# A change to a kernel

A Trainium2 kernel in raw Bass. Each change is traced through the code before it is run; then its result is given, and at the end why.

## The inputs

From the reference program:

~~~python
kernel_name = 'mk_prb_d1_jaxref_r8_d59b60'
_drawn_inputs = setup_inputs
def setup_inputs(seed: int=0):
    np.random.seed(seed)
    _w = jnp.asarray
    def _L0_attn_setup():
        import jax, jax.numpy as jnp
        import numpy as np
        N_HEADS = 16
        ROPE_BASE = 10000.0
        def _rope_tables(seq_len, d_head, dtype):
            inv_freq = 1.0 / ROPE_BASE ** (jnp.arange(0, d_head, 2, dtype=jnp.float32) / d_head)
            t = jnp.arange(seq_len, dtype=jnp.float32)
            freqs = t[:, None] * inv_freq[None, :]
            return (jnp.cos(freqs).astype(dtype), jnp.sin(freqs).astype(dtype))
        def _apply_rope(x, cos, sin):
            half = x.shape[-1] // 2
            x1, x2 = (x[..., :half], x[..., half:])
            return jnp.concatenate([x1 * cos - x2 * sin, x2 * cos + x1 * sin], axis=-1)
        key = jax.random.key(seed)
        k1, k2, k3 = jax.random.split(key, 3)
        d_model = 128
        x = jax.random.normal(k1, (2, 256, d_model), dtype=jnp.float32)
        w_qkv = jax.random.normal(k2, (d_model, 3 * d_model), dtype=jnp.float32) * d_model ** (-0.5)
        w_out = jax.random.normal(k3, (d_model, d_model), dtype=jnp.float32) * d_model ** (-0.5)
        return {'x': x, 'w_qkv': w_qkv, 'w_out': w_out}
    _L0_attn_in = _L0_attn_setup()
    def _L0_ffn_setup():
        import jax, jax.numpy as jnp
        import numpy as np
        D_MODEL = 128
        D_FF = 512
        NUM_EXPERTS = 8
        B, N = (16, 128)
        key = jax.random.key(seed)
        ks = jax.random.split(key, 7)
        s_in = 1.0 / np.sqrt(D_MODEL)
        s_ff = 1.0 / np.sqrt(D_FF)
        return {'x': jax.random.normal(ks[0], (B, N, D_MODEL), dtype=jnp.float32), 'Wr': jax.random.uniform(ks[1], (D_MODEL, NUM_EXPERTS), jnp.float32, -s_in, s_in), 'br': jax.random.uniform(ks[2], (NUM_EXPERTS,), jnp.float32, -s_in, s_in), 'W1': jax.random.uniform(ks[3], (NUM_EXPERTS, D_MODEL, D_FF), jnp.float32, -s_in, s_in), 'b1': jax.random.uniform(ks[4], (NUM_EXPERTS, D_FF), jnp.float32, -s_in, s_in), 'W2': jax.random.uniform(ks[5], (NUM_EXPERTS, D_FF, D_MODEL), jnp.float32, -s_ff, s_ff), 'b2': jax.random.uniform(ks[6], (NUM_EXPERTS, D_MODEL), jnp.float32, -s_ff, s_ff)}
    _L0_ffn_in = _L0_ffn_setup()
    _d = {'L0_attn_x': _L0_attn_in['x'], 'L0_attn_w_qkv': _L0_attn_in['w_qkv'], 'L0_attn_w_out': _L0_attn_in['w_out'], 'L0_ffn_Wr': _L0_ffn_in['Wr'], 'L0_ffn_br': _L0_ffn_in['br'], 'L0_ffn_W1': _L0_ffn_in['W1'], 'L0_ffn_b1': _L0_ffn_in['b1'], 'L0_ffn_W2': _L0_ffn_in['W2'], 'L0_ffn_b2': _L0_ffn_in['b2']}
    _x0 = _d['L0_attn_x']
    _d['L0_attn_x'] = jax.random.normal(jax.random.fold_in(jax.random.key(seed), 1), (16, 512, 128), dtype=_x0.dtype)
    del _x0
    return _d
def setup_inputs(seed=0):
    import zlib
    import numpy as np
    out = dict(_drawn_inputs(seed))
    spreads = {}
    factors = {'L0_ffn_b1': 3.023}
    for name, (base, spread) in spreads.items():
        noise = np.random.default_rng([zlib.crc32(name.encode()), seed]).standard_normal(out[name].shape)
        drawn = base * np.exp(spread * noise) if base else spread * noise
        out[name] = jnp.asarray(drawn.astype(out[name].dtype))
    for name, factor in factors.items():
        out[name] = (out[name] * factor).astype(out[name].dtype)
    return out
~~~

## The kernel

This version passes the check below. Parts that the changes do not touch are left out, as marked.

~~~python
import concourse.bass as bass
from concourse import mybir
from contextlib import ExitStack
def layernorm_attention_moe_kernel(
    nc: bass.Bass,
    x: bass.AP,
    w_qkv: bass.AP,
    w_out: bass.AP,
    Wr: bass.AP,
    br: bass.AP,
    W1: bass.AP,
    b1: bass.AP,
# ... lines 13 to 24 left out
):
# ... lines 26 to 32 left out
    B, S, D = x.shape
    E, _, F = W1.shape
    H = 16
    DH = D // H
    SCALE = float(DH) ** -0.5
    EPS = 1e-5
    TT = S // 128
    FC = F // 128
    KB = 64
    NBLK = S // KB
    PH = 4
    SLOTS = 18
    BANK = 512
# ... lines 46 to 58 left out
    GROUP_OPS = [1, 2, 2, 2, 1]
    N_MASK = 2 * 2 * sum(GROUP_OPS)
    def masked_after(half, group):
        return half * N_MASK // 2 + 2 * sum(GROUP_OPS[:group + 1])
# ... lines 63 to 70 stand in the diff
    N_PV = 2 * len(PV_PARTS)
    def row(b, off):
        return 2 * b[0] + (b[1] + off) if isinstance(b, tuple) else b + off
    def at(n_per_row, b, off, j):
        if isinstance(b, tuple):
            return b[0] * (2 * n_per_row) + ((b[1] + off) * n_per_row + j + 1)
# ... lines 77 to 84 stand in the diff
        return dram[half, 0:3 * DH, :].rearrange("(c d) (s n) -> d s c n", c=3, n=S)\
            .rearrange("d s c n -> (d s) c n")
    x_v = x.rearrange("b (t p) d -> b p t d", p=128)
    out_v = out.rearrange("b (t p) d -> b p t d", p=128)
    ctx = ExitStack()
    with ctx:
        def sb(name, shape, dt):
            return ctx.enter_context(nc.sbuf_tensor(name, shape, dt))
        def sem(name):
            return ctx.enter_context(nc.semaphore(name))
# ... lines 95 to 98 left out
        x_in = sb("x_in", [128, TT, D], fp32)
        x_res = sb("x_res", [128, TT, D], fp32)
        out_sb = sb("out_sb", [128, TT, D], fp32)
        xnT = [sb(f"xnT{i}", [128, S], fp32) for i in range(2)]
        x_sum = sb("x_sum", [128, 1], fp32)
        x_mean = sb("x_mean", [128, 1], fp32)
# ... lines 105 to 115 left out
        m_parts = sb("m_parts", [64, 2, 3, KB], bf16)
        pv_sb = sb("pv_sb", [128, 2, S], fp32)
        numer = sb("numer", [128, S], fp32)
# ... lines 119 to 124 stand in the diff
        w2_sb = [sb(f"w2_sb{i}", [128, FC, D], fp32) for i in range(2)]
        b1_sb = [sb(f"b1_sb{i}", [128, FC], fp32) for i in range(2)]
        b2_sb = [sb(f"b2_sb{i}", [128, D], fp32) for i in range(2)]
        wqkv_sb = sb("wqkv_sb", [128, 3 * D], fp32)
        w_rope_hi = sb("w_rope_hi", [128, 4, D], fp32r)
        w_rope_lo = sb("w_rope_lo", [128, 4, D], fp32r)
        xnT_hi = [sb(f"xnT_hi{i}", [128, S], fp32r) for i in range(2)]
        xnT_lo = [sb(f"xnT_lo{i}", [128, S], fp32r) for i in range(2)]
        w_out_sb = sb("w_out_sb", [128, D], fp32)
        wr_sb = sb("wr_sb", [128, E], fp32)
# ... lines 135 to 137 left out
        route_idx = sb("route_idx", [1, 8], u32)
        ident = sb("ident", [128, 128], fp32)
# ... lines 140 to 142 left out
        scores_ps = [ctx.enter_context(nc.psum_tensor(f"scores_ps{i}", [128, 2 * BANK], fp32)) for i in range(2)]
        max_ps = ctx.enter_context(nc.psum_tensor("max_ps", [128, 2 * BANK], fp32))
        pv_ps = ctx.enter_context(nc.psum_tensor("pv_ps", [128, BANK], fp32))
        misc_ps = ctx.enter_context(nc.psum_tensor("misc_ps", [128, BANK], fp32))
        table_loaded = sem("table_loaded")
        ident_loaded = sem("ident_loaded")
        const_loaded = sem("const_loaded")
# ... lines 150 to 154 left out
        res_loaded = sem("res_loaded")
# ... lines 156 to 159 left out
        xn_done = sem("xn_done")
        xnT_ps_done = sem("xnT_ps_done")
        xnT_done = sem("xnT_done")
        hi_done = sem("hi_done")
        lo_done = sem("lo_done")
        w1_hi_done = sem("w1_hi_done")
        w1_lo_done = sem("w1_lo_done")
        mean_done = sem("mean_done")
        route_ps_done = sem("route_ps_done")
        route_done = sem("route_done")
        top_done = sem("top_done")
        expert_done = sem("expert_done")
        expert_loaded = sem("expert_loaded")
        proj_done = sem("proj_done")
        rope_done = sem("rope_done")
# ... lines 175 to 178 left out
        part2_done = sem("part2_done")
# ... lines 180 to 185 left out
        m_split = sem("m_split")
# ... lines 187 to 191 left out
        v_done = sem("v_done")
        pv_done = sem("pv_done")
        pv_copied = sem("pv_copied")
        pv_written = sem("pv_written")
# ... lines 196 to 199 left out
        residual_done = sem("residual_done")
        out_done = sem("out_done")
        ffn1_done = sem("ffn1_done")
        relu_done = sem("relu_done")
        ffn2_done = sem("ffn2_done")
# ... lines 205 to 211 stand in the diff
                step(b, b % 2, lambda off, b=b: 0 <= b + off < B)
            with eng.Fori(0, (B - 4) // 2) as i:
                step((i, 1), 1, lambda off: True)
                step((i, 2), 0, lambda off: True)
            for b in range(B - 3, B + 1):
                step(b, b % 2, lambda off, b=b: 0 <= b + off < B)
        @block.sync
        def _(sp):
            sp.dma_start(x_in[:, :, :], x_v[0, :, :, :]).then_inc(x_loaded, 16)
            sp.dma_start(ident[:, :], ident_dram).then_inc(ident_loaded, 16)
            sp.dma_start(wqkv_sb[:, :], w_qkv).then_inc(const_loaded, 16)
            sp.dma_start(wr_sb[:, :], Wr).then_inc(const_loaded, 16)
            sp.dma_start(br_sb[:, :], br.rearrange("(a e) -> a e", a=1)).then_inc(const_loaded, 16)
            sp.dma_start(cosT[:, :], cos_dram).then_inc(const_loaded, 16)
# ... lines 226 to 236 left out
            def write_parts(b, qk):
                split = value(sp, at(2, b, 2, qk))
# ... lines 239 to 245 left out
            def load_stack(b, off, half, par, last_use):
                free, written = value(sp, last_use), value(sp, at(32, b, off, 31))
                if later(free):
                    sp.wait_ge(scores_done, free)
                sp.wait_ge(parts_written[half], written)
                cols = slice(half * HALF_COLS, (half + 1) * HALF_COLS)
                for g in range(2):
                    q, k = (dram[half, 0:3 * DH, g * HALF_COLS:(g + 1) * HALF_COLS].rearrange("(c d) n -> d c n", c=3)
                            for dram in (q_parts_dram, k_parts_dram))
                    for q_part, row, n in RUNS:
                        to = slice(ROW_GROUP * g + row, ROW_GROUP * g + row + n * DH)
                        sp.dma_start(k_stack[par][to, cols], k[:, 0:n, :]).then_inc(stack_loaded[half], 16)
                        sp.dma_start(q_stack[par][to, cols],
                                     q[:, q_part:q_part + 1, :].to_broadcast([DH, n, HALF_COLS]))\
                          .then_inc(stack_loaded[half], 16)
            def load_m_rows(b, off, half, par):
                sp.wait_ge(m_split, at(8, b, off, 4 * half + 3))
                for part in range(3):
                    for r in range(2):
                        col = half * HALF_COLS + 2 * S * r
                        sp.dma_start(q_stack[par][M_ROW + part:128:ROW_GROUP, col:col + 2 * S]
                                     .rearrange("g (a q) -> g a q", q=KB), m_parts[32 * r:32 * r + 32, half, part, :])\
                          .then_inc(m_rows_loaded[half], 16)
            def write_pv(half):
                sp.dma_start(pv_dram[128 * half:128 * half + 128, :], pv_sb[:, half, :]).then_inc(pv_written, 16)
            def gather(b, off):
                sp.wait_ge(pv_written, at(32, b, off, 31))
# ... lines 273 to 315 stand in the diff
                        sp.wait_ge(attn_done, first)
                    sp.wait_ge(pv_copied, second)
                    write_pv(0)
# ... lines 319 to 328 stand in the diff
        def _(pool):
            pool.memset(minus_half[:, :], -0.5).then_inc(half_ready, 1)
            pool.wait_ge(half_ready, 1)
            def fill_pads():
                pads = [(0, 8, 0.0), (64, 0, 0.0), (0, 16, 1.0), (64, 16, 0.0), (0, 24, 0.0), (64, 24, 1.0)]
                pool.wait_ge(rstd_done, 1)
                for n in range(12):
                    first, col, fill = pads[n % 6]
                    if later(v := n):
                        pool.wait_ge(pad_ready, v)
                    pool.memset(v_pad[n // 6][first:first + 64, :, :, col:col + 8], fill).then_inc(pad_ready, 1)
                pool.wait_ge(pad_ready, 12)
# ... lines 341 to 347 left out
            def mask_group(b, half, group):
# ... lines 349 to 362 left out
                pool.wait_ge(const_loaded, CONSTS)
                pool.wait_ge(masked, both)
            def rotate(b, qk):
                pool.wait_ge(rope_done, at(4, b, 2, 2 * qk + 1))
                pool.tensor_tensor(rope_a[:, qk, :], rope_a[:, qk, :], rope_b[:, qk, :], ALU.add)\
                    .then_inc(rotated, 1)
            def rest(b, qk):
                pool.wait_ge(part0_done, at(2, b, 2, qk))
                pool.tensor_tensor(rope_b[:, qk, :], rope_a[:, qk, :], parts[:, qk, 0, :], ALU.subtract)\
                    .then_inc(rest_done, 1)
            def last_part(b, qk):
                pool.wait_ge(part1_done, at(2, b, 2, qk))
                pool.tensor_tensor(parts[:, qk, 2, :], rope_b[:, qk, :], parts[:, qk, 1, :], ALU.subtract)\
# ... lines 376 to 416 stand in the diff
            act.wait_ge(half_ready, 1)
            nc.scalar.activation(x_sum[:, :], minus_half[:, 0:1], ACT.Exp).then_inc(table_loaded, 1)
            act.wait_ge(table_loaded, 1)
            def exp(b, k):
                act.wait_ge(scores_done, at(SLOTS, b, 0, k))
                last = k % 9 // 2
                if later(v := at(N_PV, b, 0, last) if k >= 9 else at(N_PV, b, -1, 5 + last)):
                    act.wait_ge(pv_done, v)
                nc.scalar.activation(probs[:, k % 9, :], scores_ps[k % 2][:, :], ACT.Exp, scale=SCALE)\
                  .then_inc(exp_done, 1)
            def copy_pv(b, off, half):
                act.wait_ge(pv_done, at(N_PV, b, off, 5 * half + 4))
                nc.scalar.activation(pv_sb[:, half, :], pv_ps[:, :], ACT.Copy).then_inc(pv_copied, 1)
            def relu(b, par, c):
                act.wait_ge(ffn1_done, at(FC, b, 1, c))
                nc.scalar.activation(hT[:, c, :], misc_ps[:, :], ACT.Relu, bias=b1_sb[1 - par][:, c:c + 1])\
                  .then_inc(relu_done, 1)
            def part(b, qk, i):
                src = rope_a if i == 0 else rope_b
                act.wait_ge(rotated if i == 0 else rest_done, at(2, b, 2, qk))
                if i == 0 and qk == 0:
                    for half in range(2):
                        if later(v := at(32, b, 1, 31)):
                            act.wait_ge(parts_written[half], v)
                nc.scalar.activation(parts[:, qk, i, :], src[:, qk, :], ACT.Copy)\
                  .then_inc(part0_done if i == 0 else part1_done, 1)
            def step(b, par, has):
# ... lines 444 to 463 stand in the diff
                        for r in range(2):
                            nc.scalar.activation(
# ... lines 466 to 483 stand in the diff
            pe.wait_ge(ident_loaded, 16)
            def slot_cols(half, r, pp):
                return half * HALF_COLS + (2 * r + pp) * S
            def scores(b, par, k):
                half, chunk = k // 9, k % 9
                freed, loaded = value(pe, at(SLOTS, b, 0, k - 2)), value(pe, at(M_LOADS, b, 0, M_LOADS - 1))
                pe.wait_ge(ident_loaded, 16)
                if chunk == 0:
                    pe.wait_ge(m_rows_loaded[half], loaded)
# ... lines 493 to 496 left out
                for pp, j, col in pieces(chunk):
                    for g in range(2):
                        heads = slice(ROW_GROUP * g, ROW_GROUP * g + ROWS)
                        for r in range(2):
                            c = slot_cols(half, r, pp)
                            last = nc.tensor.matmul(
# ... lines 503 to 506 left out
            def max_scores(b, par, k):
                half, chunk = k // 9, k % 9
                freed, loaded = value(pe, at(SLOTS, b, 1, k - 1)), value(pe, at(LOADS, b, 1, LOADS - 1))
# ... lines 510 to 539 left out
            def pv(b, off, par, half, i):
# ... lines 541 to 545 left out
                for j in PV_PARTS[i]:
                    for p in range(PH):
                        ch, col = PLACE[p % 2, j]
                        col += BANK * (p // 2)
                        last = nc.tensor.matmul(pv_ps[32 * p:32 * p + 32, KB * j:S],
# ... lines 551 to 553 left out
                last.then_inc(pv_done, 1)
            def transpose_max(b, off, half):
                pe.wait_ge(row_max_done, at(16, b, off, 8 * half + 7))
                for r in range(2):
                    last = nc.tensor.matmul(misc_ps[32 * r:32 * r + 32, 0:KB],
                                            row_max[:, half, :, :].rearrange("q p i -> q (p i)"),
                                            ident[:, KB * r:KB * r + KB], start=True, stop=True)
                last.then_inc(maxT_done, 1)
            def split_product(ps, w_hi, w_lo, par):
# ... lines 563 to 608 stand in the diff
                                misc_ps[64 * r:64 * r + 64, KB * j:KB * j + KB],
                                xnT[1 - par][:, KB * j:KB * j + KB],
# ... lines 611 to 633 stand in the diff
                        pe.wait_ge(out_done, at(1, b, -2, 0))
                    pe.wait_ge(attn_done, at(1, b, -1, 0))
                    for t in range(TT):
# ... lines 637 to 654 stand in the diff
                        scores(b, par, k)
                    if has(1):
                        max_scores(b, par, k)
                    if k in PV_SLOT and has(PV_SLOT[k][0]):
                        off, half, i = PV_SLOT[k]
# ... lines 660 to 663 left out
        def _(dve):
            def order_weights():
                w_rope = hT[:, :, 0:D]
                dve.wait_ge(const_loaded, CONSTS)
                for qk in range(2):
                    for half in range(2):
                        src = wqkv_sb[:, qk * D + 64 * half:qk * D + 64 * half + 64]\
                            .rearrange("k (h d) -> k d h", d=DH)
                        plain, swapped = (w_rope[:, 2 * qk + i, 64 * half:64 * half + 64]
                                          .rearrange("k (d h) -> k d h", d=DH) for i in range(2))
                        nc.vector.tensor_copy(plain, src).then_inc(w_ready, 1)
                        nc.vector.tensor_copy(swapped[:, 0:4, :], src[:, 4:8, :]).then_inc(w_ready, 1)
                        nc.vector.tensor_copy(swapped[:, 4:8, :], src[:, 0:4, :]).then_inc(w_ready, 1)
                dve.wait_ge(w_ready, 12)
                nc.vector.tensor_copy(w_rope_hi[:, :, :], w_rope).then_inc(w_ready, 1)
                dve.wait_ge(w_ready, 13)
                nc.vector.tensor_tensor(w_rope_lo[:, :, :], w_rope, w_rope_hi[:, :, :], ALU.subtract)\
                  .then_inc(w_ready, 1)
# ... lines 682 to 696 left out
            def split_max(b, off, half):
# ... lines 698 to 700 left out
                dve.wait_ge(maxT_done, at(2, b, off, half))
                nc.vector.tensor_scalar(m_parts[:, half, 0, :], mT, -1.0, None, ALU.mult).then_inc(m_split, 1)
                dve.wait_ge(m_split, at(8, b, off, 4 * half))
                nc.vector.scalar_tensor_tensor(out=m_rest[:, :], in0=mT, scalar=-1.0, in1=m_parts[:, half, 0, :],
                                               op0=ALU.mult, op1=ALU.subtract).then_inc(m_split, 1)
                dve.wait_ge(m_split, at(8, b, off, 4 * half + 1))
                nc.vector.tensor_copy(m_parts[:, half, 1, :], m_rest[:, :]).then_inc(m_split, 1)
# ... lines 708 to 719 stand in the diff
                k, k_rest = rope_a[:, 1, :], rope_b[:, 1, :]
                dve.wait_ge(rope_done, 4)
                dve.wait_ge(rotated, 1)
                nc.vector.tensor_tensor(k, k, k_rest, ALU.add).then_inc(rotated, 1)
                dve.wait_ge(part0_done, 2)
                dve.wait_ge(rest_done, 1)
                nc.vector.tensor_tensor(k_rest, k, parts[:, 1, 0, :], ALU.subtract).then_inc(rest_done, 1)
                dve.wait_ge(part1_done, 2)
                dve.wait_ge(part2_done, 1)
# ... lines 729 to 742 stand in the diff
                    dve.wait_ge(expert_loaded, v)
                nc.vector.max_index(route_idx[:, :], route_max[:, :], route[:, :]).then_inc(expert_done, 1)
            def reciprocals(b, quarter):
# ... lines 746 to 749 left out
            def normalise(b):
                dve.wait_ge(recip_done, at(4, b, -1, 3))
                nc.vector.tensor_tensor(numer[:, :], numer[:, :], denom[:, :], ALU.mult).then_inc(attn_done, 1)
            def ln_stats(b):
                dve.wait_ge(x_loaded, at(16, b, 3, 15))
                for t in range(TT):
                    nc.vector.bn_stats(stats[:, t, :], x_in[:, t, :]).then_inc(stats_done, 1)
                for t in range(TT):
                    done = value(dve, at(TT, b, 3, t))
                    dve.wait_ge(x_loaded, 16)
                    dve.wait_ge(stats_done, done)
                    nc.vector.bn_aggr(mean_var[:, t, :], stats[:, t, :]).then_inc(aggr_done, 1)
                dve.wait_ge(aggr_done, at(TT, b, 3, TT - 1))
                nc.vector.tensor_scalar(var_eps[:, :], mean_var[:, :, 1], EPS, None, ALU.add).then_inc(var_done, 1)
            def ln_apply(b):
                dve.wait_ge(rstd_done, at(1, b, 3, 0))
                for t in range(TT):
                    nc.vector.tensor_scalar(x_in[:, t, :], x_in[:, t, :], mean_var[:, t, 0:1], rstd[:, t:t + 1],
                                            ALU.subtract, ALU.mult).then_inc(xn_done, 1)
            def step(b, par, has):
# ... lines 770 to 817 stand in the diff
_OUTS = [((16, 512, 128), 'float32')]
def _constants():
    import numpy as np
    from concourse import mybir
    bf16 = mybir.dt.np(mybir.dt.bfloat16)
    S, DH, KB, MASKED = 512, 8, 64, -1e30
    ident = np.eye(128, dtype=np.float32)
# ... lines 825 to 858 left out
~~~

## The check

Each version is built for the chip and then run in the instruction-level simulator with its race detector on. The run must end, and the outputs must be finite and agree with the reference within bounds. A version can fail by a data race, a semaphore race, a deadlock, NaN or inf, wrong values, a read of memory that it has not written, or a refusal by the build. The simulator fills memory that was never written with NaN and refuses most reads of bytes that still belong to an earlier tile.

## Change 1, to the kernel above

~~~diff
--- before.py
+++ after.py
@@ -63,8 +63,9 @@
     PV_PARTS = [[0], [1, 7], [2, 6], [3, 5], [4]]
     PV_SLOT = {5: (0, 0, 0), 6: (0, 0, 1), 8: (0, 0, 2), 10: (0, 0, 3), 12: (0, 0, 4),
                14: (0, 1, 0), 15: (0, 1, 1), 17: (0, 1, 2), 1: (-1, 1, 3), 3: (-1, 1, 4)}
-    RECIP_SLOTS = [7, 8, 9, 10]
-    FFN_SLOTS = [8, 9, 10, 12]
+    RECIP_SLOTS = [7, 8, 10, 10]
+    FFN_SLOTS = [5, 6, 7, 8]
+    FFN2_SLOTS = {9: [0], 10: [1, 2], 11: [3]}
     LOADS = 16 * 2 * 2 * len(RUNS)
     M_LOADS = 16 * 2 * 3
     CONSTS = 15 * 16
@@ -77,8 +78,10 @@
         return min((b + off) * n_per_row + j + 1, B * n_per_row)
     def later(value):
         return not isinstance(value, int) or value > 0
-    def proj_slot(b, i):
-        return (1, 2, 2, 2)[i] if b == -2 else 3 + i
+    def projections(b, k):
+        if k == 17:
+            return [(3, i) for i in range(4)] if b == -3 else [(3, 0)]
+        return [(2, k + 1)] if k <= 2 and b != -2 else []
     def value(eng, v):
         return v if isinstance(v, int) else eng.to_reg(v)
     def parts_view(dram, half):
@@ -119,6 +122,7 @@
         denom = sb("denom", [128, S], fp32)
         hT = sb("hT", [128, FC, S], fp32)
         ffn = [sb(f"ffn{i}", [128, TT, D], fp32) for i in range(2)]
+        resid = sb("resid", [128, TT, D], fp32)
         w1_sb = sb("w1_sb", [128, F], fp32)
         w1_hi = sb("w1_hi", [128, F], fp32r)
         w1_lo = sb("w1_lo", [128, F], fp32r)
@@ -205,7 +209,7 @@
         ffn_done = sem("ffn_done")
         stored = sem("stored")
         def proj_bank(b, i):
-            return scores_ps[i // 2][:, BANK * (i % 2):BANK * (i % 2) + BANK] if b == -2 else misc_ps[:, :]
+            return scores_ps[i // 2][:, BANK * (i % 2):BANK * (i % 2) + BANK] if b == -3 else misc_ps[:, :]
         block = ctx.enter_context(nc.Block())
         def rows(eng, step):
             for b in range(-3, 1):
@@ -273,43 +277,47 @@
                 src = pv_dram.rearrange("(a e r) n -> e a r n", e=2, r=16)
                 for e, dst in enumerate((numer, denom)):
                     sp.dma_start(dst[:, :], src[e]).then_inc(gathered, 16)
+            def load_experts(b, par):
+                first, second = value(sp, at(1, b, 1, 0)), value(sp, at(1, b, 3, 0))
+                split = value(sp, at(1, b, 2, 0)) if b != -3 else None
+                sp.wait_ge(const_loaded, CONSTS)
+                if later(first):
+                    sp.wait_ge(ffn_done, first)
+                sp.wait_ge(expert_done, second)
+                if split is not None:
+                    sp.wait_ge(w1_lo_done, split)
+                e = sp.value_load(route_idx[0:1, 0:1], min_val=0, max_val=E - 1)
+                sp.dma_start(w1_sb[:, :], W1[e, :, :]).then_inc(expert_loaded, 16)
+                sp.dma_start(w2_sb[1 - par][:, :, :], W2[e, :, :].rearrange("(c p) d -> p c d", p=128))\
+                  .then_inc(expert_loaded, 16)
+                with nc.allow_non_contiguous_dma(reason="a bias value per partition"):
+                    sp.dma_start(b1_sb[1 - par][:, :], b1[e, :].rearrange("(c p) -> p c", p=128))\
+                      .then_inc(expert_loaded, 16)
+                    sp.dma_start(b2_sb[1 - par][:, :], b2[e, :].unsqueeze(0).to_broadcast([128, D]))\
+                      .then_inc(expert_loaded, 16)
             def step(b, par, has):
-                if has(1):
-                    load_stack(b, 1, 1, 1 - par, at(SLOTS, b, -1, 17))
                 if has(3) and b != -3:
                     sp.wait_ge(xnT_ps_done, at(1, b, 2, 0))
                     sp.dma_start(x_in[:, :, :], x_v[row(b, 3), :, :, :]).then_inc(x_loaded, 16)
+                if has(1):
+                    load_stack(b, 1, 1, 1 - par, at(SLOTS, b, -1, 17))
+                if has(-1):
+                    sp.wait_ge(pv_copied, at(2, b, -1, 1))
+                    write_pv(1)
                 if has(0):
                     load_m_rows(b, 0, 1, par)
                 if has(-1):
-                    sp.wait_ge(pv_copied, at(2, b, -1, 1))
-                    write_pv(1)
                     gather(b, -1)
-                if has(2):
-                    first, second = value(sp, at(1, b, 0, 0)), value(sp, at(1, b, 2, 0))
-                    split = value(sp, at(1, b, 1, 0)) if b != -2 else None
-                    sp.wait_ge(const_loaded, CONSTS)
-                    if later(first):
-                        sp.wait_ge(ffn_done, first)
-                    sp.wait_ge(expert_done, second)
-                    if split is not None:
-                        sp.wait_ge(w1_lo_done, split)
-                    e = sp.value_load(route_idx[0:1, 0:1], min_val=0, max_val=E - 1)
-                    sp.dma_start(w1_sb[:, :], W1[e, :, :]).then_inc(expert_loaded, 16)
-                    sp.dma_start(w2_sb[par][:, :, :], W2[e, :, :].rearrange("(c p) d -> p c d", p=128))\
-                      .then_inc(expert_loaded, 16)
-                    with nc.allow_non_contiguous_dma(reason="a bias value per partition"):
-                        sp.dma_start(b1_sb[par][:, :], b1[e, :].rearrange("(c p) -> p c", p=128))\
-                          .then_inc(expert_loaded, 16)
-                        sp.dma_start(b2_sb[par][:, :], b2[e, :].unsqueeze(0).to_broadcast([128, D]))\
-                          .then_inc(expert_loaded, 16)
                 if has(2):
                     for qk in range(2):
                         write_parts(b, qk)
+                    load_stack(b, 2, 0, par, at(SLOTS, b, 0, 8))
+                if has(0):
+                    if later(v := at(1, b, -1, 0)):
+                        sp.wait_ge(residual_done, v)
+                    sp.dma_start(x_res[:, :, :], x_v[row(b, 0), :, :, :]).then_inc(res_loaded, 16)
                 if has(1):
                     load_m_rows(b, 1, 0, 1 - par)
-                if has(2):
-                    load_stack(b, 2, 0, par, at(SLOTS, b, 0, 8))
                 if has(0):
                     first, second = value(sp, at(1, b, -1, 0)), value(sp, at(2, b, 0, 0))
                     if later(first):
@@ -319,10 +327,8 @@
                 if has(-1):
                     sp.wait_ge(out_done, at(1, b, -1, 0))
                     sp.dma_start(out_v[row(b, -1), :, :, :], out_sb[:, :, :]).then_inc(stored, 16)
-                if has(0):
-                    if later(v := at(16, b, -1, 15)):
-                        sp.wait_ge(stored, v)
-                    sp.dma_start(x_res[:, :, :], x_v[row(b, 0), :, :, :]).then_inc(res_loaded, 16)
+                if has(3):
+                    load_experts(b, par)
             rows(sp, step)
             sp.wait_ge(stored, 16 * B)
         @block.gpsimd
@@ -376,41 +382,44 @@
                     .then_inc(part2_done, 1)
             def step(b, par, has):
                 for k in range(SLOTS):
-                    if k == 2 and has(2):
-                        pool.wait_ge(hi_done, at(1, b, 2, 0))
-                        pool.tensor_tensor(xnT_lo[par][:, :], xnT[par][:, :], xnT_hi[par][:, :], ALU.subtract)\
-                            .then_inc(lo_done, 1)
+                    if k == 1 and has(2):
+                        rotate(b, 0)
+                    if k == 3 and has(2):
+                        rest(b, 0)
+                        if b != -2:
+                            rotate(b, 1)
                     if k == 4 and has(-1):
                         added, loaded = value(pool, at(1, b, -1, 0)), value(pool, at(16, b, -1, 15))
+                        taken = value(pool, at(1, b, -2, 0))
                         pool.wait_ge(const_loaded, CONSTS)
                         pool.wait_ge(ffn_done, added)
                         pool.wait_ge(res_loaded, loaded)
-                        ffn_sum = ffn[1 - par][:, :, :]
-                        pool.tensor_tensor(ffn_sum, ffn_sum, x_res[:, :, :], ALU.add).then_inc(residual_done, 1)
+                        if later(taken):
+                            pool.wait_ge(out_done, taken)
+                        pool.tensor_tensor(resid[:, :, :], ffn[1 - par][:, :, :], x_res[:, :, :], ALU.add)\
+                            .then_inc(residual_done, 1)
                     if k == 5 and has(2):
-                        rotate(b, 0)
-                    if k == 7 and has(2):
-                        rest(b, 0)
-                        if b != -2:
-                            rotate(b, 1)
-                    if k == 9 and has(2):
                         last_part(b, 0)
                         if b != -2:
                             rest(b, 1)
-                    if k == 11 and has(2) and b != -2:
-                        last_part(b, 1)
-                    if k == 14 and has(3):
+                    if k == 6 and has(3):
                         pool.wait_ge(var_done, at(1, b, 3, 0))
                         pool.tensor_tensor(rstd[:, :], var_eps[:, :], minus_half[:, :], ALU.pow)\
                             .then_inc(rstd_done, 1)
-                    if k == 15 and has(2):
+                    if k == 7 and has(2) and b != -2:
+                        last_part(b, 1)
+                    if k == 11 and has(2):
                         pool.wait_ge(w1_hi_done, at(1, b, 2, 0))
                         pool.tensor_tensor(w1_lo[:, :], w1_sb[:, :], w1_hi[:, :], ALU.subtract)\
                             .then_inc(w1_lo_done, 1)
+                    if k == 16 and has(3):
+                        pool.wait_ge(hi_done, at(1, b, 3, 0))
+                        pool.tensor_tensor(xnT_lo[1 - par][:, :], xnT[1 - par][:, :], xnT_hi[1 - par][:, :],
+                                           ALU.subtract).then_inc(lo_done, 1)
                     if k in GROUP_SLOT and has(0):
                         mask_group(b, *GROUP_SLOT[k])
-                if b == -3:
-                    fill_pads()
+                    if k == 7 and b == -3:
+                        fill_pads()
             rows(pool, step)
         @block.scalar
         def _(act):
@@ -444,20 +453,11 @@
                 for k in range(SLOTS):
                     if has(0):
                         exp(b, k)
-                    if k == 0 and has(2):
-                        if later(v := at(1, b, 1, 0)):
-                            act.wait_ge(mean_done, v)
-                        act.wait_ge(xnT_ps_done, at(1, b, 2, 0))
-                        nc.scalar.activation(xnT[par][:, :], misc_ps[:, :], ACT.Identity, accum_out=x_sum[:, :])\
-                          .then_inc(xnT_done, 1)
-                    if k == 1 and has(2):
-                        act.wait_ge(xnT_done, at(1, b, 2, 0))
-                        nc.scalar.activation(xnT_hi[par][:, :], xnT[par][:, :], ACT.Copy).then_inc(hi_done, 1)
+                    if k == 2 and has(2):
+                        part(b, 0, 0)
                     if k == 3 and has(-1):
                         copy_pv(b, -1, 1)
-                    if k == 6 and has(2):
-                        part(b, 0, 0)
-                    if k == 7 and has(1):
+                    if k == 3 and has(1):
                         if b == -1:
                             act.wait_ge(pad_ready, 12)
                         act.wait_ge(v_ps_done, at(1, b, 1, 0))
@@ -466,18 +466,27 @@
                                 v_pad[1 - par][64 * r:64 * r + 64, :, :, 8 * r:8 * r + 8],
                                 misc_ps[64 * r:64 * r + 64, :].rearrange("k (j p d) -> k j p d", j=NBLK, d=DH),
                                 ACT.Copy).then_inc(v_done, 1)
-                    if k == 8 and has(2):
+                    if k == 4 and has(2):
                         part(b, 0, 1)
                         part(b, 1, 0)
                     if k in FFN_SLOTS and has(1):
                         relu(b, par, FFN_SLOTS.index(k))
+                    if k == 6 and has(2):
+                        part(b, 1, 1)
                     if k == 10 and has(2):
-                        part(b, 1, 1)
+                        act.wait_ge(expert_loaded, at(64, b, 2, 63))
+                        nc.scalar.activation(w1_hi[:, :], w1_sb[:, :], ACT.Copy).then_inc(w1_hi_done, 1)
                     if k == 12 and has(0):
                         copy_pv(b, 0, 0)
-                    if k == 14 and has(2):
-                        act.wait_ge(expert_loaded, at(64, b, 2, 63))
-                        nc.scalar.activation(w1_hi[:, :], w1_sb[:, :], ACT.Copy).then_inc(w1_hi_done, 1)
+                    if k == 14 and has(3):
+                        if later(v := at(1, b, 2, 0)):
+                            act.wait_ge(mean_done, v)
+                        act.wait_ge(xnT_ps_done, at(1, b, 3, 0))
+                        nc.scalar.activation(xnT[1 - par][:, :], misc_ps[:, :], ACT.Identity, accum_out=x_sum[:, :])\
+                          .then_inc(xnT_done, 1)
+                    if k == 15 and has(3):
+                        act.wait_ge(xnT_done, at(1, b, 3, 0))
+                        nc.scalar.activation(xnT_hi[1 - par][:, :], xnT[1 - par][:, :], ACT.Copy).then_inc(hi_done, 1)
             rows(act, step)
         @block.tensor
         def _(pe):
@@ -563,46 +572,25 @@
                 nc.tensor.matmul(ps, w_hi, xnT_hi[par][:, :], start=True, stop=False)
                 nc.tensor.matmul(ps, w_hi, xnT_lo[par][:, :], start=False, stop=False)
                 return nc.tensor.matmul(ps, w_lo, xnT_hi[par][:, :], start=False, stop=True)
-            def project(b, par, i, has):
+            def project(b, off, par, i):
                 if i == 0:
-                    pe.wait_ge(lo_done, at(1, b, 2, 0))
-                    if b == -2:
+                    pe.wait_ge(lo_done, at(1, b, off, 0))
+                    if b == -3:
                         pe.wait_ge(w_ready, 14)
                     else:
-                        pe.wait_ge(route_done, at(1, b, 2, 0))
-                elif b != -2:
-                    pe.wait_ge(rope_done, at(4, b, 2, i - 1))
+                        pe.wait_ge(route_done, at(1, b, off, 0))
+                elif b != -3:
+                    pe.wait_ge(rope_done, at(4, b, off, i - 1))
                 split_product(proj_bank(b, i), w_rope_hi[:, i, :], w_rope_lo[:, i, :], par).then_inc(proj_done, 1)
             def misc(b, par, k, has):
-                if k == 0 and has(2):
-                    if later(v := at(1, b, 0, 0)):
-                        pe.wait_ge(ffn_done, v)
-                    pe.wait_ge(xn_done, at(TT, b, 2, TT - 1))
-                    for t in range(TT):
-                        last = nc.tensor.transpose(misc_ps[:, 128 * t:128 * t + 128], x_in[:, t, :], ident[:, :])
-                    last.then_inc(xnT_ps_done, 1)
-                if k == 1 and has(0):
-                    pe.wait_ge(xnT_done if has(2) else ffn_done, at(1, b, 2 if has(2) else 0, 0))
-                    transpose_max(b, 0, 1)
-                if k == 2 and b == -2:
-                    pe.wait_ge(const_loaded, CONSTS)
-                if k == 2 and has(2):
-                    if later(v := at(8, b, 0, 5)):
-                        pe.wait_ge(m_split, v)
-                    else:
-                        pe.wait_ge(xnT_done, at(1, b, 2, 0))
-                    pe.wait_ge(mean_done, at(1, b, 2, 0))
-                    nc.tensor.matmul(misc_ps[0:1, 0:E], x_mean[:, :], wr_sb[:, :], start=True, stop=True)\
-                      .then_inc(route_ps_done, 1)
-                if has(2):
-                    for i in range(4):
-                        if proj_slot(b, i) == k:
-                            project(b, par, i, has)
-                if k == 7 and has(1):
+                for off, i in projections(b, k):
+                    if has(off):
+                        project(b, off, par if off == 2 else 1 - par, i)
+                if k == 3 and has(1):
                     if has(2):
                         pe.wait_ge(rope_done, at(4, b, 2, 3))
-                    elif later(v := at(8, b, 0, 5)):
-                        pe.wait_ge(m_split, v)
+                    elif later(v := at(1, b, -2, 0)):
+                        pe.wait_ge(out_done, v)
                     for j in range(NBLK):
                         for r in range(2):
                             last = nc.tensor.matmul(
@@ -611,23 +599,40 @@
                                 wqkv_sb[:, 2 * D:3 * D].rearrange("k (h r c) -> k h r c", r=2, c=2 * DH)[:, :, r, :],
                                 start=True, stop=True)
                     last.then_inc(v_ps_done, 1)
+                if k == 4 and has(0):
+                    if has(1):
+                        pe.wait_ge(v_done, at(2, b, 1, 1))
+                    else:
+                        pe.wait_ge(out_done, at(1, b, -2, 0))
+                    transpose_max(b, 0, 1)
                 if k in FFN_SLOTS and has(1):
                     c = FFN_SLOTS.index(k)
                     if c == 0:
-                        pe.wait_ge(v_done, at(2, b, 1, 1))
+                        if has(0):
+                            pe.wait_ge(m_split, at(8, b, 0, 5))
+                        else:
+                            pe.wait_ge(v_done, at(2, b, 1, 1))
                         pe.wait_ge(w1_lo_done, at(1, b, 1, 0))
-                    if c in (1, 2):
+                    else:
                         pe.wait_ge(relu_done, at(FC, b, 1, c - 1))
-                    if c == 3:
-                        pe.wait_ge(m_split, at(8, b, 1, 1))
                     split_product(misc_ps[:, :], w1_hi[:, 128 * c:128 * c + 128], w1_lo[:, 128 * c:128 * c + 128],
                                   1 - par).then_inc(ffn1_done, 1)
-                if k == 11 and has(1):
-                    pe.wait_ge(relu_done, at(FC, b, 1, 2))
+                if k in FFN2_SLOTS and has(1):
+                    if k == 9:
+                        pe.wait_ge(relu_done, at(FC, b, 1, FC - 1))
+                    for t in FFN2_SLOTS[k]:
+                        for c in range(FC):
+                            last = nc.tensor.matmul(misc_ps[:, 128 * t:128 * t + 128],
+                                                    hT[:, c, 128 * t:128 * t + 128], w2_sb[1 - par][:, c, :],
+                                                    start=(c == 0), stop=(c == FC - 1))
+                    if k == 11:
+                        last.then_inc(ffn2_done, 1)
+                if k == 12 and has(1):
+                    pe.wait_ge(ffn_done, at(1, b, 1, 0))
                     transpose_max(b, 1, 0)
                 if k == 13 and has(-1):
                     if has(1):
-                        pe.wait_ge(relu_done, at(FC, b, 1, FC - 1))
+                        pe.wait_ge(m_split, at(8, b, 1, 1))
                     elif has(0):
                         pe.wait_ge(m_split, at(8, b, 0, 5))
                     else:
@@ -637,18 +642,23 @@
                         last = nc.tensor.matmul(misc_ps[:, 128 * t:128 * t + 128], numer[:, 128 * t:128 * t + 128],
                                                 w_out_sb[:, :], start=True, stop=True)
                     last.then_inc(proj_out_done, 1)
-                if k in (15, 16, 17) and has(1):
-                    if k == 15:
-                        pe.wait_ge(relu_done, at(FC, b, 1, FC - 1))
-                        if has(-1):
-                            pe.wait_ge(out_done, at(1, b, -1, 0))
-                    for t in {15: [0], 16: [1, 2], 17: [3]}[k]:
-                        for c in range(FC):
-                            last = nc.tensor.matmul(misc_ps[:, 128 * t:128 * t + 128],
-                                                    hT[:, c, 128 * t:128 * t + 128], w2_sb[1 - par][:, c, :],
-                                                    start=(c == 0), stop=(c == FC - 1))
-                    if k == 17:
-                        last.then_inc(ffn2_done, 1)
+                if k == 14 and has(3):
+                    if has(-1):
+                        pe.wait_ge(out_done, at(1, b, -1, 0))
+                    elif has(1):
+                        pe.wait_ge(m_split, at(8, b, 1, 1))
+                    elif has(2):
+                        pe.wait_ge(route_done, at(1, b, 2, 0))
+                    pe.wait_ge(xn_done, at(TT, b, 3, TT - 1))
+                    for t in range(TT):
+                        last = nc.tensor.transpose(misc_ps[:, 128 * t:128 * t + 128], x_in[:, t, :], ident[:, :])
+                    last.then_inc(xnT_ps_done, 1)
+                if k == 15 and has(3):
+                    if b == -3:
+                        pe.wait_ge(const_loaded, CONSTS)
+                    pe.wait_ge(mean_done, at(1, b, 3, 0))
+                    nc.tensor.matmul(misc_ps[0:1, 0:E], x_mean[:, :], wr_sb[:, :], start=True, stop=True)\
+                      .then_inc(route_ps_done, 1)
             def step(b, par, has):
                 for k in range(SLOTS):
                     if has(0):
@@ -708,12 +718,11 @@
                 dve.wait_ge(m_split, at(8, b, off, 4 * half + 2))
                 nc.vector.tensor_tensor(m_parts[:, half, 2, :], m_rest[:, :], m_parts[:, half, 1, :],
                                         ALU.subtract).then_inc(m_split, 1)
-            def rope(b, i):
-                dve.wait_ge(proj_done, at(4, b, 2, i))
+            def rope(b, off, i):
+                dve.wait_ge(proj_done, at(4, b, off, i))
                 dst, table = ((rope_a, cosT), (rope_b, sinT))[i % 2]
-                if i % 2:
-                    if later(v := at(2, b, 1, i // 2)):
-                        dve.wait_ge(part2_done, v)
+                if later(v := at(2, b, off - 1, i // 2)):
+                    dve.wait_ge(part2_done, v)
                 nc.vector.tensor_tensor(dst[:, i // 2, :], proj_bank(b, i), table[:, :], ALU.mult)\
                   .then_inc(rope_done, 1)
             def first_k_parts():
@@ -729,14 +738,14 @@
                 nc.vector.tensor_tensor(parts[:, 1, 2, :], k_rest, parts[:, 1, 1, :], ALU.subtract)\
                   .then_inc(part2_done, 1)
             def router(b):
-                dve.wait_ge(route_ps_done, at(1, b, 2, 0))
+                dve.wait_ge(route_ps_done, at(1, b, 3, 0))
                 nc.vector.tensor_tensor(route[:, :], misc_ps[0:1, 0:E], br_sb[:, :], ALU.add)\
                   .then_inc(route_done, 1)
-                done = value(dve, at(1, b, 2, 0))
+                done = value(dve, at(1, b, 3, 0))
                 dve.wait_ge(const_loaded, CONSTS)
                 dve.wait_ge(route_done, done)
                 nc.vector.max(route_max[:, :], route[:, :]).then_inc(top_done, 1)
-                loaded = value(dve, at(64, b, 1, 63))
+                loaded = value(dve, at(64, b, 2, 63))
                 dve.wait_ge(const_loaded, CONSTS)
                 dve.wait_ge(top_done, done)
                 if later(v := loaded):
@@ -770,48 +779,50 @@
                 for k in range(SLOTS):
                     if has(1):
                         block_maxima(b, k)
-                    if k == 0 and has(0):
+                    for off, i in projections(b, k):
+                        if has(off):
+                            rope(b, off, i)
+                    if k == 3 and has(0):
                         row_maxima(b, 0, 1)
-                    if k == 1 and has(2):
-                        dve.wait_ge(xnT_done, at(1, b, 2, 0))
-                        nc.vector.tensor_scalar(x_mean[:, :], x_sum[:, :], 1.0 / S, None, ALU.mult)\
-                          .then_inc(mean_done, 1)
-                    if k == 1 and has(0):
+                    if k == 4 and has(0):
                         split_max(b, 0, 1)
-                    if k == 2 and has(2):
-                        router(b)
-                    if has(2):
-                        for i in range(4):
-                            if proj_slot(b, i) == k:
-                                rope(b, i)
-                    if k == 8 and b == -2:
+                    if k == 4 and b == -2:
                         first_k_parts()
+                    if k == 5 and has(3):
+                        ln_stats(b)
+                    if k == 6 and has(3):
+                        ln_apply(b)
+                    if k == 6 and b == -3:
+                        order_weights()
                     if has(-1):
                         for quarter in [n for n in range(4) if RECIP_SLOTS[n] == k]:
                             reciprocals(b, quarter)
                     if k == 9 and has(1):
                         row_maxima(b, 1, 0)
                     if k == 11 and has(1):
+                        dve.wait_ge(ffn2_done, at(1, b, 1, 0))
+                        if later(v := at(1, b, -1, 0)):
+                            dve.wait_ge(residual_done, v)
+                        nc.vector.tensor_tensor(ffn[1 - par][:, :, :],
+                                                misc_ps[:, :].rearrange("p (t d) -> p t d", d=D),
+                                                b2_sb[1 - par][:, :].unsqueeze(1).to_broadcast([128, TT, D]),
+                                                ALU.add).then_inc(ffn_done, 1)
+                    if k == 12 and has(1):
                         split_max(b, 1, 0)
                     if k == 12 and has(-1):
                         normalise(b)
                     if k == 13 and has(-1):
                         dve.wait_ge(proj_out_done, at(1, b, -1, 0))
                         dve.wait_ge(residual_done, at(1, b, -1, 0))
+                        if later(v := at(16, b, -2, 15)):
+                            dve.wait_ge(stored, v)
                         nc.vector.tensor_tensor(out_sb[:, :, :], misc_ps[:, :].rearrange("p (t d) -> p t d", d=D),
-                                                ffn[1 - par][:, :, :], ALU.add).then_inc(out_done, 1)
-                    if k == 14 and has(3):
-                        ln_stats(b)
+                                                resid[:, :, :], ALU.add).then_inc(out_done, 1)
                     if k == 15 and has(3):
-                        ln_apply(b)
-                    if k == 15 and b == -3:
-                        order_weights()
-                    if k == 17 and has(1):
-                        dve.wait_ge(ffn2_done, at(1, b, 1, 0))
-                        nc.vector.tensor_tensor(ffn[1 - par][:, :, :],
-                                                misc_ps[:, :].rearrange("p (t d) -> p t d", d=D),
-                                                b2_sb[1 - par][:, :].unsqueeze(1).to_broadcast([128, TT, D]),
-                                                ALU.add).then_inc(ffn_done, 1)
+                        dve.wait_ge(xnT_done, at(1, b, 3, 0))
+                        nc.vector.tensor_scalar(x_mean[:, :], x_sum[:, :], 1.0 / S, None, ALU.mult)\
+                          .then_inc(mean_done, 1)
+                        router(b)
             rows(dve, step)
 _INS = ['L0_attn_x', 'L0_attn_w_qkv', 'L0_attn_w_out', 'L0_ffn_Wr', 'L0_ffn_br', 'L0_ffn_W1', 'L0_ffn_b1',
         'L0_ffn_W2', 'L0_ffn_b2']
~~~

### Trace

1. Hunks in order.
 - Tables: `RECIP_SLOTS`, `FFN_SLOTS` = 5..8, new `FFN2_SLOTS`. `projections` replaces `proj_slot`.
 - New SBUF buffer `resid`, 2048 bytes per partition. `proj_bank` now tests `b == -3`.
 - sync: `load_experts` works on row b+3 and ends the step. `write_pv(1)`, `load_stack(b,2,0)` and the `x_res` load move; the latter waits on `residual_done`.
 - gpsimd: rotate/rest/last_part at 1, 3, 5, 7; residual into `resid`; rstd at 6; w1_lo at 11; xnT_lo at 16 for row b+3; pads at 7.
 - scalar: parts at 2, 4, 6; v copy at 3; w1_hi at 10; xnT and hi at 14 and 15 for row b+3.
 - tensor: new `misc_ps` sequence.
 - vector: `rope` takes `off`; router, layernorm and `ffn` add move; the `out_sb` write waits on `stored`.

2. Are all four projections of each row made once? At b=-3, k=17 gives (3,0)..(3,3), row 0. At b=-2, k=0..2 give nothing and k=17 gives row 1, i=0. At b=-1, k=0,1,2 give row 1, i=1,2,3. In the loop (i,1), k=17 gives row 2i+4, i=0. At b=12, k=17 starts row 15; at b=13, k=0..2 finish it and `has(3)` is false. The `rope_done` count for row 1, i=0 is 5, and `at(4,-1,2,0)` is 5. Each projection is made once, with matching counts.

3. Parity: row b+3 and row b+1 both have parity 1-par, and `project(b, off, par if off == 2 else 1 - par, i)` agrees. The bank for b=-3 is one of the four `scores_ps` banks, so matmul i+1 may run beside the vector read of bank i.

4. `misc_ps` is one bank with many users. A middle trip:
 - k=0..2: project i waits `rope_done` of i-1.
 - k=3: v waits `rope_done, at(4, b, 2, 3)`.
 - k=4: `transpose_max(b,0,1)` waits `v_done, at(2, b, 1, 1)`, the second scalar copy.
 - k=5: FFN c=0 waits `m_split, at(8, b, 0, 5)`. That is the second op of half 1, the last reader of `mT`.
 - k=6..8 wait `relu_done` of c-1; k=9 waits c=3.
 - k=12 waits `ffn_done, at(1, b, 1, 0)`; k=13 waits `m_split, at(8, b, 1, 1)`.
 - k=14 waits `out_done`; k=15 waits `mean_done`, which follows `xnT_done`; k=17 waits `route_done`.
 Every previous reader is covered.

5. The same bank at the ends.
 - b=-3, k=14: nothing earlier used it.
 - b=-2, k=14: `route_done, at(1, b, 2, 0)` = 1 covers the row-0 router read.
 - b=-1, k=5: `has(0)` is false, so `v_done` is used. b=-1, k=14: `m_split` ≥ 2.
 - b=14, k=3: `has(2)` is false, so it waits `out_done` ≥ 13; b=13's last use was k=13, row 12, the 13th.
 - b=15, k=4: `out_done` ≥ 14, row 13. b=15, k=13: `m_split` of half 1.
 No gap at either end.

6. Does the second-layer group lose a partial sum? Each t has `start=(c == 0)` and finishes its four matmuls before the next t. The Trainium skill's PSUM page says such a start clears bits over the bank but not data, so completed columns keep their values.

7. `v_pad[1 - par]` is the riskiest moved write. Row b+1's v copy moves from k=7 to k=3, while row b-1's last PV product, slot 3, reads the same buffer. At k=3 `copy_pv(b, -1, 1)` comes first with `act.wait_ge(pv_done, at(N_PV, b, off, 5 * half + 4))`, the tenth count, and both sit on the scalar queue in that order. The reader is finished. For b=-1, `pad_ready` 12 covers the memsets; they wait `rstd_done` 1, set at gpsimd k=6 before `fill_pads` at k=7.

8. `rope_a`/`rope_b`: row b+3, i=0 is written at k=17. It waits `part2_done, at(2, b, 2, 0)`, set at gpsimd k=5. `last_part` waits part1, which waits rest, which waits part0, so every reader of both buffers is behind it. The wait now applies to i=0 and 2 too, as the single buffer requires. At b=-3 the values are -1 and 0, skipped.

9. b=-2 start-up: rotate(0) at gpsimd k=1, part at scalar k=2, rest at 3, scalar part(0,1) at 4. Scalar part(1,0) waits `rotated` 2, supplied by `first_k_parts` at vector k=4. Its `part0_done` 2 follows; `rest_done` 2 releases scalar k=6; `part2_done` 1 comes from gpsimd k=5. Each increment follows a wait on its predecessor, so no cycle and no mixed count.

10. Experts. `load_experts(-3)` waits `expert_done` 1, from vector k=15 of b=-3. In a middle row it waits `ffn_done` for row b+1 (last readers of `w2_sb[1 - par]`, `b1`, `b2`), `w1_lo_done` for b+2 (last reader of `w1_sb`), and `expert_done` for b+3. The router rewrites `route_idx` only after `expert_loaded, at(64, b, 2, 63)`, hence after the earlier `value_load`. `w1_hi` is rewritten at scalar k=10 after relu c=3 at k=8 waited for the fourth `ffn1_done`.

11. `xnT[1 - par]`, hi and lo for row b+3 replace row b+1. Their last readers are v at k=3 and FFN at 5..8; scalar waited on `v_ps_done` and `ffn1_done`, and gpsimd waits `hi_done`. `x_sum` is guarded by `mean_done` for b+2, `x_mean` by the vector queue's wait on `route_ps_done`. `x_in` reload waits `xnT_ps_done, at(1, b, 2, 0)`.

12. Residual path: `ffn[1 - par]` for row b+1 is written after `residual_done` for b-1. `resid` is written after `out_done` for b-2, and read after `residual_done` for b-1. `x_res` reload waits for the add that read it. `out_sb` waits `stored` for b-2. In the loop's first trip `at(1, (0,1), -2, 0)` gives 0 and `at(16, (0,1), -2, 15)` gives 0, both trivially met. `resid` is fp32 SBUF, legal for gpsimd and vector; the gpsimd add takes no PSUM operand.

13. sync-queue cycle? `write_pv(1)` needs scalar k=3; `load_m_rows(b,0,1)` needs vector k=4; `gather` precedes reciprocals at 7; `write_parts` needs gpsimd k=7; `load_stack(b,2,0)` needs `scores_done` k=8; `load_m_rows(b,1,0)` needs vector k=12; the store needs 13; experts need 15. Scores k=9 needs only the m rows already issued. The waits rise in slot order, except that of the `x_res` load for `residual_done`, gpsimd k=4, which comes behind the k=8 wait and is met earlier. `gather` overwrites `numer` after the previous step's `out_done` wait, so its matmul reader is finished.

14. gpsimd cycle? k=7 waits part1 from scalar k=6, which follows relu c=1 and thus tensor k=6. If PV slot 6 precedes that FFN and its mask group came at gpsimd slot 7 or later, this would close a cycle. `GROUP_SLOT` and the tensor order are left out, so this remains open. Exp frees such chunks by about slot 2, and the same concern at gpsimd k=16 needs only scores 15 and earlier masks.

15. `row_maxima(b,0,1)` moves from k=0 to k=3, behind block maxima of half 0. Its buffer is left out. Half 0 is already reduced at k=9 after `block_maxima(b, 9)` of half 1, which is consistent with separate halves but does not settle the case. The full SBUF total cannot be formed.

16. No fault found in the printed lines. The riskiest access is the early `v_pad` copy, closed by the `pv_done` wait in `copy_pv`. What remains is the unseen mask slots and the maxima buffer. The forecast is that the version passes.

Verdict before the run: it passes the check (chance of passing: 82 in 100).

### Result

The version failed with a data race.

~~~text
RaceCondition: Single-core race (core 0)
WRITE(pv_sb) without proper synchronization with prior op READ(pv_sb) that updates pv_written to 464, but this WRITE only waited on pv_written >= 448. The prior op is SDMA packets on HWDGE queue of SP (qSPDynamicHW) engines 0,1,2,3,4,5,6,7,8,9,10,11,12,13,14,15 (#818 on engine 0).
Prior Instruction I-686 :  SP DMACopy wait:S[pv_copied]>=29 out=[dt.float32@pv_dram_set:[[512, 128], [1, 512]]] in=[dt.float32@pv_sb_set:[[1024, 128], [1, 512]]] queue=qSPDynamicHW mode=Copy oob_is_err=True cce_op=AluOpType.bypass single_packet=False ant_dge_precooked=True  update:S[pv_written]+=16
Current Instruction I-2263 : ACT Activation wait:S[pv_done]>=155 out=[dt.float32@pv_sb_set:[[1024, 128], [1, 512]]] in=[dt.float32@pv_ps_set:[[512, 128], [1, 512]], 0, 1, 0] func=ActivationFunctionType.Copy  update:S[pv_copied]++1
~~~

## Trying a fix

The prior `pv_written` count, 464 = 29 × 16, is row 14's `write_pv(0)`. The current `pv_done` wait, 155, is row 15's `copy_pv(b, 0, 0)` at b=15, overwriting that half; 448 covers only row 13. `copy_pv` never waits on `pv_written`. Before the change the 16-engine `x_res` load of step 14 followed `write_pv(0)` on the queue, so its landing proved the read done; the pool waits `res_loaded` at k=4, and the order likely reached scalar through masks and PV. The moved `x_res` lines put that load first. Middle rows have later loads; b=15 has no `has(1)`. Scalar must wait for both writes of the previous row: 16 less would leave half 1's increment unordered. Half 1's later copy inherits this wait. Waiting at the write keeps the moved load.

~~~diff
--- before.py
+++ after.py
@@ -435,4 +435,6 @@
                   .then_inc(exp_done, 1)
             def copy_pv(b, off, half):
+                if half == 0 and later(v := at(32, b, off - 1, 31)):
+                    act.wait_ge(pv_written, v)
                 act.wait_ge(pv_done, at(N_PV, b, off, 5 * half + 4))
                 nc.scalar.activation(pv_sb[:, half, :], pv_ps[:, :], ACT.Copy).then_inc(pv_copied, 1)
~~~

At b=15 the new wait is 480, above the missing 464. The next `pv_written` increment belongs to `write_pv(0)` of the row being copied, which waits for this copy, so no uncounted increment races. Row b-1's second write is issued after scalar k=3, before the k=12 wait, so no cycle appears. Row 0 skips it. No space is added. The remaining risk is another ending that lost its cover with the moved loads, or one in left-out lines. Chance of passing: 85 in 100.

The patched version passed the check.

The pass confirms that the missing `pv_written` order was the fault and that the new wait closes it; the patched version was not run on a chip. The wait also makes half 0's copy wait for the previous row's half 1 write. "448 covers only row 13" is false: 448 = 32 · 14 covers rows 0 to 13. The route through masks and PV was a guess at left-out lines.

## Why change 1 failed

The rule comes from the Trainium skill's DMA page: a later descriptor proves an earlier one's read finished only on the same engine's queue. The `x_res` load gave that proof on all 16 engines. At b=15 the `gather` wait for `pv_written` is SP's own, and the m-row loads that tensor awaits at k=9 use few of the engines. A chip lacks the order too and could send overwritten values, though the long gap makes that rare (not run).

The trace in hindsight. Step 7 used `copy_pv(b, -1, 1)` as a guard for `v_pad` but never asked who still reads its destination `pv_sb`; `pv_done` by itself shows that the product is ready, and at b=15 it does not show that half 0 of `pv_sb` has been read. Step 12 followed the moved `x_res` load for `x_res` alone. Step 13 treated "The waits rise in slot order" as a deadlock test and did not ask whether SP's `gather` wait reaches scalar. Step 16's "No fault found in the printed lines" is false. Tracing b=15, where `has(1)`, `has(2)` and `has(3)` are all false, would have shown that scalar has no `expert_loaded` wait before `copy_pv(b, 0, 0)` at k=12. That wait is already absent at b=14, but there `has(1)` still holds, and in `max_scores` the tensor queue waits at k=9 for vector's `block_max_done` of k=8, which follows the `gathered` wait of the first reciprocals at k=7. That this order covers b=14 rests in part on left-out lines. The open doubts in steps 14 and 15 were not the fault; the patched version passed with those lines unchanged.

To carry over. When a DMA is moved on a queue, list the earlier DMAs whose reads of other buffers its completion was proving finished, and retrace each reused staging buffer at the last rows, where the conditional loads drop out. On the SP or ACT queue, count a later DMA whose full count has been waited for as proof of the earlier one's reads only for the engines that the two share.
